# A change to a kernel

A Trainium2 kernel in raw Bass. Each change is traced through the code before it is run; then its result is given, and at the end why.

## The inputs

From the reference program:

~~~python
kernel_name = 'mk_macaron_d1_jaxref_r8_43d6f5'
~~~

The reference program's inputs, by name, type and shape:

~~~text
L0_attn_x: float32 [4, 1024, 256]
L0_attn_w_q: float32 [256, 256]
L0_attn_w_k: float32 [256, 256]
L0_attn_w_v: float32 [256, 256]
L0_attn_w_o: float32 [256, 256]
L0_attn_gate: float32 [1]
L0_attn_memories: float32 [4, 256, 256]
L0_attn_memory_norms: float32 [4, 256]
L0_ffn_w_gate: float32 [1024, 256]
L0_ffn_w_up: float32 [1024, 256]
L0_ffn_w_down: float32 [256, 1024]
~~~

## The kernel

This version passes the check below. Parts that the changes do not touch are left out, as marked.

~~~python
from contextlib import ExitStack
import concourse.bass as bass
from concourse import mybir
F32 = mybir.dt.float32
F32R = mybir.dt.float32r
BF16 = mybir.dt.bfloat16
ALU = mybir.AluOpType
ACT = mybir.ActivationFunctionType
AX = mybir.AxisListType
P = 128
B, S, D, F = 4, 1024, 256, 1024
HEADS, HD, MEM = 16, 16, 4
# ... lines 13 to 15 left out
CW = CT * P
CHUNKS = TILES // CT
DK = D // P
# ... lines 19 to 21 left out
GROUPS, GH = 4, 4
# ... lines 23 to 34 left out
    def __init__(self, sem, credit=0, step=1):
        self.sem, self.credit, self.step = sem, credit, step
    def after(self, i):
        return (i + (self.credit + 1)) * self.step
# ... lines 39 to 41 left out
def quads():
    out = []
    for qc, kbs in enumerate(((0, 1, 2, 3), (4, 0, 5, 1, 6, 2, 7, 3))):
        for kb in kbs:
            q0 = max(qc * CW, kb * P)
            out.append((qc, kb, (qc + 1) * CW - q0, kb >= qc * CT))
    return out
QUADS = quads()
NQ = len(QUADS)
FIRST_QUAD, LAST_QUAD = (0, CT), (CT - 1, NQ - 1)
DIAG = [sum(q[3] for q in QUADS[:i]) for i in range(NQ)]
# ... lines 53 to 67 left out
def masked_by_dve(G, u):
    in_front = G == 0 or G == 1 and u < NU0
# ... lines 70 to 78 left out
def timeline(next1, next2):
    walk1 = [(1, u) for u in range(NU0, NU)] * next1 + [(2, u) for u in range(NU0)] * next2
    walk2 = []
    for i in range(1, NQ + next1):
        walk2 += [("scores2", i, 0), ("scores2", i, 1), ("pv", i - 1)]
        if i == MAX0 and next1:
            walk2.append(("maxrows", 1, 0))
    walk2 += [("pv", NQ - 1)] * (not next1)
    if not next1:
        for phase, quad in enumerate(BEGIN):
            walk2.insert(walk2.index(("scores2", quad, 0)), ("begin", phase))
        walk2.insert(-1, ("begin", len(BEGIN)))
# ... lines 91 to 95 left out
    read, probs = [900, 1800], {0: 2500}
    while walk2 or units < len(walk1):
        ready = ring[-RING]
        if walk2:
# ... lines 100 to 102 left out
            elif step[0] == "pv":
                ready = max(probs[step[1]], o_free if step[1] in FIRST_QUAD else 0)
            elif step[0] == "begin":
                ready = t
            elif units < RING:
# ... lines 108 to 124 left out
        if step[0] == "scores2":
            _, _, w, diag = QUADS[step[1] % NQ]
# ... lines 127 to 133 left out
        elif step[0] == "pv":
            t += 4 * QUADS[step[1]][2] * PE_COL + 60
            if step[1] in LAST_QUAD:
                act = max(act, t + HOP) + CW * ACT_COL + ACT_STEP
                o_free = act + HOP
        elif step[0] == "begin":
# ... lines 140 to 168 left out
        for step, _, n in steps:
# ... lines 170 to 187 left out
def build(nc, x, wg, wu, wd, wq, wk, wv, wo, memT, norms, gate, out):
    ctx = ExitStack()
    with ctx:
        def sem(name):
            return ctx.enter_context(nc.semaphore(name))
        def sb(name, shape, dt=F32, where=ctx):
            return where.enter_context(nc.sbuf_tensor(name, shape, dt))
# ... lines 195 to 214 left out
        xT = pair("xT", [P, DK, CW])
# ... lines 216 to 257 left out
        with ExitStack() as r:
# ... lines 259 to 265 left out
            Osb = sb("Osb", [P, 2, CW], F32, r)
            den = sb("den", [P, HEADS * S // P], F32, r)
            with ExitStack() as f2:
                oT = pair("oT", [P, DK, CW], f2)
                o_in = sb("o_in", [P, 2, DK, CW], F32, f2)
                gated2 = sb("gated2", [P, 2, CW], F32, f2)
            slot(1)
            PT = sb("PT", [P, 2 * GH, CW], F32, r)
# ... lines 274 to 281 left out
        bank = [ctx.enter_context(nc.psum_tensor(f"bank{i}", [P, CW], F32)) for i in range(4)]
# ... lines 283 to 292 left out
        class Ln:
            def __init__(self, tag, xT):
                self.xT = xT
# ... lines 296 to 298 left out
                self.xn_done, self.xTr_done = sem("xn_done" + tag), sem("xTr_done" + tag)
                self.xh_done, self.xl_done = sem("xh_done" + tag), sem("xl_done" + tag)
        ln_f, ln_p = Ln("_f", xT), Ln("_p", xTp)
        class Ffn:
            def __init__(self, tag):
# ... lines 304 to 312 left out
                if self.second:
                    self.o_in = Tally(sem("o_in_done"), 0, 16)
                    self.o_div = Tally(sem("o_div"))
                    self.oh, self.ol = Tally(sem("oh")), Tally(sem("ol"))
# ... lines 317 to 321 left out
        ffn1, ffn2 = Ffn("1"), Ffn("2")
# ... lines 323 to 334 left out
        raw_ready, raw_step = Tally(sem("raw_ready")), sem("raw_step")
        rawT_done, raw_turned = Tally(sem("rawT_done")), Tally(sem("raw_turned"))
        rel_ready, rexp_done, rmax_done = Tally(sem("rel_ready")), Tally(sem("rexp_done")), Tally(sem("rmax_done"))
        am_ready, am_done = Tally(sem("am_ready")), Tally(sem("am_done"), 2)
        am_step = sem("am_step")
        scaled_done, sum_step, sum_done = Tally(sem("scaled_done")), sem("sum_step"), Tally(sem("sum_done"), 2)
        stack_in = [Tally(sem(f"stack_in{g}"), 0, 16 * 18) for g in range(GROUPS)]
        v_in = [Tally(sem(f"v_in{g}"), 0, 16) for g in range(GROUPS)]
        k_ones = [sem(f"k_ones{g}") for g in range(GROUPS)]
        ones_ok, ones_out = sem("ones_ok"), sem("ones_out")
        s_ready, ring_free = Tally(sem("s_ready")), Tally(sem("ring_free"))
        slots_ok, mx_done = sem("slots_ok"), Tally(sem("mx_done"))
        st_ready, p_done = Tally(sem("st_ready")), Tally(sem("p_done"), 2)
        masked, pv_done = Tally(sem("masked")), Tally(sem("pv_done"), 2)
        mT_ready = Tally(sem("mT_ready"), 1)
        mh_done = Tally(sem("mh_done"))
        neg_done, neg_rest = Tally(sem("neg_done")), sem("neg_rest")
        mm_done, ml_done = Tally(sem("mm_done")), Tally(sem("ml_done"))
        mrow_in = [Tally(sem(f"mrow_in{i}"), 1, 16 * 3) for i in range(2)]
        o_out = Tally(sem("o_out"), 1)
        O_out = [Tally(sem(f"O_out{qc}"), 1, 16) for qc in range(2)]
        def apart(eng):
            eng.nop(nofuse=True)
        def dve_stats(dve, ln, n, chunk):
            if not first(n):
                dve.wait_ge(ln.mv_done, n * CT)
                dve.wait_ge(ln.ve_done, n)
                apart(dve)
            for t in range(CT):
                if first(n) and t % 2 == 0:
                    dve.wait_ge(x0_in[t // 2], 16)
                dve.bn_stats(ln.stats[:, t, :], X[:, chunk * CT + t, :]).then_inc(ln.st_done, 1)
            for t in range(CT):
                dve.wait_ge(ln.st_done, n * CT + (t + 1))
                apart(dve)
                dve.bn_aggr(ln.mv[:, t, :], ln.stats[:, t, :]).then_inc(ln.mv_done, 1)
        def pool_rstd(pool, ln, n):
            pool.wait_ge(ln.mv_done, n * CT + CT)
            if not first(n):
                pool.wait_ge(ln.rs_done, n)
            apart(pool)
            pool.tensor_scalar(ln.veps[:, :], ln.mv[:, :, 1], LN_EPS, None, ALU.add).then_inc(ln.ve_done, 1)
            pool.wait_ge(ln.ve_done, n + 1)
            if not first(n):
                pool.wait_ge(ln.xn_done, n * CT)
            pool.tensor_tensor(ln.rstd[:, :], ln.veps[:, :], neg_half[:, :], ALU.pow).then_inc(ln.rs_done, 1)
        def dve_norm(dve, ln, n, chunk):
            dve.wait_ge(ln.rs_done, n + 1)
            if not first(n):
                dve.wait_ge(ln.xTr_done, n * DK)
            for t in range(CT):
                dve.tensor_scalar(xn[:, t, :], X[:, chunk * CT + t, :], ln.mv[:, t, 0:1], ln.rstd[:, t:t + 1],
                                  ALU.subtract, ALU.mult).then_inc(ln.xn_done, 1)
        def pe_xT(pe, ln, n, at):
            pe.wait_ge(ln.xn_done, n * CT + CT)
            if not first(n):
                pe.wait_ge(ln.xl_done, n * DK)
            for k in range(DK):
                for t in range(CT):
                    last = pe.transpose(at[k][:, t * P:(t + 1) * P], xn[:, t, k * P:(k + 1) * P], ident[:, :])
                last.then_inc(ln.xTr_done, 1)
        def pe_first_xT(pe):
            for _ in range(WARM):
                pe.matmul(bank[3][:, 0:P], ident[:, :], ident[:, :], start=True, stop=True)
            for t in range(CT):
                pe.wait_ge(ln_f.xn_done, t + 1)
                for k in range(DK):
                    last = pe.transpose(bank[k][:, t * P:(t + 1) * P], xn[:, t, k * P:(k + 1) * P], ident[:, :])
                    if t == CT - 1:
                        last.then_inc(ln_f.xTr_done, 1)
        def pe_first_up(pe):
            for w, dst, ready, free in ((wgs, half(0), ffn1.g_ready, ffn1.silu_done),
                                        (wus, half(2), ffn1.u_ready, ffn1.mul_done)):
                pe.wait_ge(free.sem, free.after(-2))
                for n, (a, b, k) in enumerate(((0, 0, 0), (1, 0, 0), (0, 0, 1), (1, 0, 1), (0, 1, 0), (0, 1, 1))):
                    pe.wait_ge(*((ln_f.xl_done, k + 1) if b else (ln_f.xh_done, k + 1)))
                    last = pe.matmul(dst, w[a][:, k, 0:P], xT[b][:, k, :], start=n == 0, stop=n == 2 * 3 - 1)
                last.then_inc(ready.sem, 1)
        def act_xT(act, ln, n, at):
# ... lines 414 to 419 stand in the diff
                dve.tensor_tensor(ln.xT[1][:, k, :], at[k][:, :], ln.xT[0][:, k, :].bitcast(F32),
                                  ALU.subtract).then_inc(ln.xl_done, 1)
        def products(pe, dst, w, x_, wi, xi, nk):
            n = 0
            for k in range(nk):
                for a, b in ((0, 0), (0, 1), (1, 0)):
                    last = pe.matmul(dst, wi(w[a], k), xi(x_[b], k), start=n == 0, stop=n == 3 * nk - 1)
                    n += 1
            return last
        def up_bank(f, c, j):
            if f.second and first(c) and j == 0:
                return bank[3][:, :], bank[0][:, :]
            return half(j % 2), half(2 + j % 2)
        def pe_up(pe, f, c, j):
            i = c * FK + j
            g_bank, u_bank = up_bank(f, c, j)
            for w, dst, ready, free in ((wgs, g_bank, f.g_ready, f.silu_done),
                                        (wus, u_bank, f.u_ready, f.mul_done)):
                pe.wait_ge(free.sem, free.after(i - 2))
                products(pe, dst, w, xT, lambda a, k: a[:, k, j * P:(j + 1) * P],
                         lambda a, k: a[:, k, :], DK).then_inc(ready.sem, 1)
        def pe_ffn_up(pe, f, c, more):
            for j in range(1 if first(c) else 0, FK):
                pe_up(pe, f, c, j)
        def pe_down(pe, f, c, t, dst):
            for j in range(FK):
                if t == 0:
                    pe.wait_ge(f.lo_done.sem, f.lo_done.after(c * FK + j))
                for n, (a, b) in enumerate(((0, 0), (0, 1), (1, 0))):
                    last = pe.matmul(dst, gT[a][:, j, t * P:(t + 1) * P], wds[b][:, j, :],
                                     start=j == 0 and n == 0, stop=j == FK - 1 and n == 2)
            last.then_inc(f.d_ready.sem, 1)
        def pe_ffn_down(pe, f, c, t):
            pe.wait_ge(f.x_done.sem, f.x_done.after(f.down_at(c) + t - 2))
            pe_down(pe, f, c, t, bank[2 + t % 2][:, 0:D])
        def proj_bank(c, t):
            return bank[(0 if t % 2 else 3) if first(c) else 2 + t % 2]
        def pe_proj(pe, f, c):
            for t in range(CT):
                dst = proj_bank(c, t)[:, 0:D]
                pe.wait_ge(f.x_done.sem, f.x_done.after(f.proj_at(c) + t - 2))
                pe.wait_ge(f.ol.sem, f.ol.after(c * DK + (DK - 1)))
                products(pe, dst, oT, wos, lambda a, k: a[:, k, t * P:(t + 1) * P],
                         lambda a, k: a[:, k, :], DK).then_inc(f.d_ready.sem, 1)
        def pe_ffn(pe, f, c, n_next):
            pe_ffn_up(pe, f, c, n_next is not None)
            if n_next is not None:
                pe_proj(pe, f, c + 1)
            for t in range(CT):
                if n_next is not None and t == CT - 1:
                    pe_xT(pe, ln_f, n_next, bank)
                pe_ffn_down(pe, f, c, t)
        def act_silu(act, f, c, j):
            i = c * FK + j
            act.wait_ge(f.g_ready.sem, f.g_ready.after(i))
            free = f.mul_done if f.second else f.lo_done
            act.wait_ge(free.sem, free.after(i - 2))
            act.activation(silu[:, j % 2, :], up_bank(f, c, j)[0], ACT.Silu).then_inc(f.silu_done.sem, 1)
        def act_hi(act, f, c, j):
            act.wait_ge(f.mul_done.sem, f.mul_done.after(c * FK + j))
            if j == 0:
                act.wait_ge(f.d_ready.sem, f.d_ready.after(c * 2 * CT + (CT - 1) if f.second else c * CT - 1))
            act.activation(gT[0][:, j, :], f.gated[:, j % 2, :], ACT.Copy).then_inc(f.hi_done.sem, 1)
        def act_ffn(act, f, c, n_next):
            for j in range(FK):
                act_silu(act, f, c, j)
                if j:
                    act_hi(act, f, c, j - 1)
                if n_next is not None and j == 4:
                    act_proj(act, f, c + 1)
            act_hi(act, f, c, FK - 1)
            if n_next is not None:
                act_xT(act, ln_f, n_next, bank)
        def act_proj(act, f, c):
            for k in range(DK):
                act.wait_ge(f.o_div.sem, f.o_div.after(c * DK + k))
                act.activation(oT[0][:, k, :], o_in[:, 0, k, :], ACT.Copy).then_inc(f.oh.sem, 1)
        def dve_proj_div(dve, f, c):
            dve.wait_ge(f.o_in.sem, f.o_in.after(c * 2 * HEADS + (2 * HEADS - 1)))
            for k in range(DK):
                dve.scalar_tensor_tensor(o_in[:, 0, k, :], o_in[:, 0, k, :], g_loc[:, 0:1], o_in[:, 1, k, :],
                                         ALU.mult, ALU.mult).then_inc(f.o_div.sem, 1)
# ... lines 502 to 504 left out
        def dve_proj_lo(dve, f, c):
            for k in range(DK):
                dve.wait_ge(f.oh.sem, f.oh.after(c * DK + k))
                dve.tensor_tensor(oT[1][:, k, :], o_in[:, 0, k, :], oT[0][:, k, :].bitcast(F32),
# ... lines 509 to 521 left out
        def dve_ffn(dve, f, c, n_next, next_chunk):
# ... lines 523 to 530 left out
            if n_next is not None:
                dve_residual(dve, f, next_chunk, f.proj_at(c + 1), 1.0)
                dve.wait_ge(f.x_done.sem, f.x_done.after(f.proj_at(c + 1) + (CT - 1)))
                dve_stats(dve, ln_f, n_next, next_chunk)
                dve_down(dve, f, c, (0, 1))
                dve_norm(dve, ln_f, n_next, next_chunk)
                dve_down(dve, f, c, (2,))
                dve_xT(dve, ln_f, n_next, bank)
# ... lines 539 to 541 left out
        def dve_down(dve, f, c, ts):
            for t in ts:
                i = f.down_at(c) + t
                dve.wait_ge(f.d_ready.sem, f.d_ready.after(i))
                dve.scalar_tensor_tensor(X[:, c * CT + t, :], bank[2 + t % 2][:, 0:D], 0.5,
# ... lines 547 to 551 left out
        def pool_ffn(pool, f, c, n_next):
            for j in range(FK):
                pool_lo(pool, f, c, j)
            if n_next is not None:
                pool_rstd(pool, ln_f, n_next)
        LAST = CHUNKS - 1
        tail_bank = [half(i) for i in range(4)]
        main_bank = [bank[i][:, :] for i in range(4)]
# ... lines 560 to 583 left out
        ring_at = [bank[0], bank[1], bank[3]]
# ... lines 585 to 593 left out
        def max_rows(eng, b, g, i):
            G = b * GROUPS + g
            for s, done in enumerate((mh_done, mm_done, ml_done)):
                eng.wait_ge(done.sem, done.after(2 * G + i))
# ... lines 598 to 602 left out
        def _(sp):
# ... lines 604 to 657 left out
            def load(b, g):
# ... lines 659 to 662 left out
                for i in range(6):
                    rows = slice(i * HD, (i + 1) * HD)
                    for qc in range(2):
                        sp.dma_start(Q[g][rows, qc, :, :], rows_of(q_parts, Q_ROWS[i], qc * CW, CW)).then_inc(done, 16)
# ... lines 667 to 687 left out
            for t in O_out:
                t.give(sp)
            def load_o(b, cc):
                sp.wait_ge(r_out.sem, r_out.after(b))
                for head in range(HEADS):
                    rows = slice(head % (HEADS // DK) * HD, (head % (HEADS // DK) + 1) * HD)
                    cols = slice(cc * CW, (cc + 1) * CW)
                    sp.dma_start(o_in[rows, 0, head // (HEADS // DK), :],
                                 o_dram[b, head // GH, head % GH, 0, :, cols]).then_inc(ffn2.o_in.sem, 16)
                    sp.dma_start(o_in[rows, 1, head // (HEADS // DK), :],
                                 r_dram[b, head, cols].partition_broadcast(HD)).then_inc(ffn2.o_in.sem, 16)
            def load_sums(b):
                for t in O_out:
# ... lines 701 to 710 left out
            def store_o(G, qc):
                sp.wait_ge(o_out.sem, o_out.after(2 * G + qc))
                sp.dma_start(o_dram[G // GROUPS, G % GROUPS, :, :, :, qc * CW:(qc + 1) * CW].rearrange(
                    "h r e q -> (h r e) q"), Osb[:, qc, :]).then_inc(O_out[qc].sem, 16)
            def core_turn(b, last=False):
                plan = turns(last)
                for g in range(GROUPS):
                    G = b * GROUPS + g
                    if G:
                        store_o(G - 1, 1)
                    if first(G):
                        max_rows(sp, *after_groups(b, g, 1), 0)
                    if not (last and g > 0):
                        if not first(G):
                            sp.wait_ge(pv_done.sem, pv_done.after(G * NQ - 1))
                        load(*after_groups(b, g, 3))
                    if not first(G) and not (last and g == GROUPS - 1):
# ... lines 728 to 732 left out
                    elif b and g == 1:
                        store_sums(b - 1)
                    store_o(G, 0)
                    if not (last and g == GROUPS - 1):
                        max_rows(sp, *after_groups(b, g, 1), 1)
                    else:
                        sp.wait_ge(ffn2.ol.sem, ffn2.ol.after(DK - 1))
# ... lines 740 to 750 left out
            def ffn2_pair(b, last=False):
                for cc in range(2):
                    c = b * 2 + cc
                    if not last:
                        sp.wait_ge(ffn2.ol.sem, ffn2.ol.after((c + 1) * DK + (DK - 1)))
# ... lines 756 to 759 left out
                    for t in range(0, CT, n):
                        tiles = slice(c * CT + t, c * CT + t + n)
                        sp.wait_ge(ffn2.x_done.sem, ffn2.x_done.after(ffn2.down_at(c) + t + n - 1))
                        sp.dma_start(out_v[:, tiles, :], X[:, tiles, :]).then_inc(ffn2.stored, 16)
            for b in range(B):
                ffn2_pair(b, b == B - 1)
            sp.wait_ge(ffn2.stored, 16 * (CHUNKS - 1 + CT))
        @block.gpsimd
        def _(pool):
# ... lines 769 to 777 left out
            pool_rstd(pool, ln_f, 0)
            for t in (ffn1.lo_done, ffn2.lo_done, pl_done, sl_done):
# ... lines 780 to 791 left out
            for c in range(CHUNKS):
# ... lines 793 to 795 left out
                for j in range(FK):
# ... lines 797 to 810 left out
                    if j == 2 and c < LAST:
                        pool_rstd(pool, ln_f, c + 1)
# ... lines 813 to 856 left out
            def causal(G, i, pair):
                if QUADS[i % NQ][3]:
                    pool.wait_ge(p_done.sem, p_done.after((G * NQ + i) * 2 + pair))
# ... lines 860 to 864 left out
            def core_turn(b, last=False):
                plan = turns(last)
                for g in range(GROUPS):
                    G = b * GROUPS + g
                    for step, a, n in plan[g]:
                        if step == "scores2":
                            causal(G, *a)
                        elif step == "maxrows":
                            row_parts(*after_groups(b, g, a[0]), a[1])
                        elif step == "begin" and a[0] == 2:
                            pool_rstd(pool, ln_f, CHUNKS)
# ... lines 876 to 898 left out
            for c in range(CHUNKS - 1):
                pool_ffn(pool, ffn2, c, c + (CHUNKS + 1))
            pool_ffn(pool, ffn2, CHUNKS - 1, None)
        @block.scalar
        def _(act):
            for t in (ffn1.silu_done, ffn2.silu_done):
# ... lines 905 to 978 left out
                act.activation(rawT_sb[:, :], raw_bank(k)[0:MEM, :], ACT.Copy,
                               accum_out=sums[:, k % 2:k % 2 + 1]).then_inc(rawT_done.sem, 1)
            def memory_softmax(b):
                act.wait_ge(rmax_done.sem, rmax_done.after(b))
                act.activation(rexp[:, :], rel[:, :], ACT.Exp, bias=rmax[:, 0:1],
                               accum_out=rsum[:, 0:1]).then_inc(rexp_done.sem, 1)
            up_part(0)
            act_xT(act, ln_f, 0, bank)
            for c in range(CHUNKS):
                k = c - 1
                for j in range(FK):
                    act_silu(act, ffn1, c, j)
                    if j:
                        act_hi(act, ffn1, c, j - 1)
                    if c == 0:
                        weights(j)
                    if k == 0 and j < CT:
                        memories_wo(j)
                    if k >= 0:
                        if j == 3:
                            act_xT(act, ln_p, k, xT_bank(k))
                        elif j == 4:
                            queries(k)
                        elif j == 5:
                            values(k, (0, 1))
                        elif j == 6:
                            values(k, (2, 3))
                            high(k, 2)
                            high(k, 3)
                act_hi(act, ffn1, c, FK - 1)
                if c < LAST:
                    act_xT(act, ln_f, c + 1, main_bank[0:2])
                if k >= 0:
                    norms_T(k)
                    middle(k, 2)
                    middle(k, 3)
                if c == 0:
                    act.activation(gate_e[:, :], gate_sb[:, :], ACT.Exp, scale=-1.0).then_inc(gate_step, 1)
                if k >= 0 and k % 2:
                    memory_softmax(k // 2)
            act_xT(act, ln_p, LAST, xT_bank(LAST))
            queries(LAST)
            values(LAST, range(CT))
            keys(LAST)
            norms_T(LAST)
            memory_softmax(B - 1)
            def memory_scale(t):
                act.wait_ge(am_ready.sem, am_ready.after(((B - 1) * BT + t) * 2 + 1))
                act.wait_ge(sum_done.sem, sum_done.after(t - 2))
                for m in (2, 3):
                    act.activation(scaled(t, m), mem_bank(B - 1, t)[1][:, m % 2 * D:(m % 2 + 1) * D], ACT.Copy,
                                   scale=coef[:, t, m:m + 1]).then_inc(scaled_done.sem, 1)
            act.wait_ge(ffn1.d_ready.sem, ffn1.d_ready.after(CHUNKS * CT - 1))
            act.wait_ge(raw_step, B * RAW)
            for t in range(BT):
                memory_scale(t)
            p_done.give(act)
            o_out.give(act)
            def negated_rows(b, g, i, n):
                m = 2 * (b * GROUPS + g) + i
                act.wait_ge(mT_ready.sem, mT_ready.after(m))
                act.wait_ge(ml_done.sem, ml_done.after(m - 2))
                act.activation(mx_rest[:, i, :], ring_at[ring_bank(n)][0:MX, 0:P], ACT.Copy,
                               scale=-1.0).then_inc(neg_done.sem, 1)
            def exps(G, i, pair):
                w = QUADS[i % NQ][2]
                if pair == 0:
                    act.wait_ge(pv_done.sem, pv_done.after(G * NQ + i - 2))
                act.wait_ge(st_ready.sem, st_ready.after((G * NQ + i) * 2 + pair))
                st = big[pair][:, :].rearrange("p (h q) -> p h q", h=2)
                h0 = (i % 2) * GH + 2 * pair
                act.activation(PT[:, h0:h0 + 2, 0:w], st[:, :, 0:w], ACT.Exp, scale=SCALE).then_inc(p_done.sem, 1)
            def core_turn(b, last=False):
                plan = turns(last)
                for g in range(GROUPS):
                    G = b * GROUPS + g
                    for step, a, n in plan[g]:
                        if step == "maxrows":
# ... lines 1057 to 1067 stand in the diff
                            act.activation(Osb[:, qc, :], bank[2][:, :], ACT.Copy).then_inc(o_out.sem, 1)
            act.wait_ge(sum_done.sem, sum_done.after(BT - 1))
            exps(0, 0, 0)
            exps(0, 0, 1)
# ... lines 1072 to 1077 stand in the diff
        @block.vector
        def _(dve):
            for f in (ffn1, ffn2):
                f.mul_done.give(dve)
                f.x_done.give(dve)
            def up_part(i):
                cols = slice(i * UW, (i + 1) * UW)
                for n, (w, raw) in enumerate(((wgs, wg_raw), (wus, wu_raw))):
                    dve.wait_ge(up_hi, 2 * i + n + 1)
                    dve.tensor_tensor(w[1][:, :, cols], raw[:, :, cols], w[0][:, :, cols].bitcast(F32),
                                      ALU.subtract).then_inc(up_lo, 1)
            def weights(j):
                if j < UP - 1:
                    up_part(j + 1)
                if j == 3:
                    for i in range(2):
                        rows = slice(i * FK // 2, (i + 1) * FK // 2)
                        dve.wait_ge(wd_hi, i + 1)
                        dve.tensor_tensor(wds[1][:, rows, :], wd_raw[:, rows, :], wds[0][:, rows, :].bitcast(F32),
                                          ALU.subtract).then_inc(wd_lo, 1)
            def late_weights(t):
                if t < 2:
                    m = slice(t * MEM // 2, (t + 1) * MEM // 2)
                    dve.wait_ge(sp_hi, 2)
                    dve.tensor_tensor(memTs[1][:, m, :, :], memT_raw[:, m, :, :], memTs[0][:, m, :, :].bitcast(F32),
                                      ALU.subtract).then_inc(sp_lo, 1)
                if t == 1:
                    dve.tensor_tensor(wos[1][:, :, :], wqkvo_raw[:, 3, :, :], wos[0][:, :, :].bitcast(F32),
                                      ALU.subtract).then_inc(sp_lo, 1)
                for i in ((), (), (0, 1), (2,))[t]:
                    w = (wqs, wks, wvs)[i]
                    dve.wait_ge(sp_hi, 3 + i)
                    dve.tensor_tensor(w[1][:, :, :], wqkvo_raw[:, i, :, :], w[0][:, :, :].bitcast(F32),
                                      ALU.subtract).then_inc(sp_lo, 1)
                if t == 3:
                    dve.wait_ge(sp_hi, 6)
                    dve.tensor_tensor(nrm[1][:, :, :], nrm_raw[:, :, :], nrm[0][:, :, :].bitcast(F32),
                                      ALU.subtract).then_inc(sp_lo, 1)
            def memories_wo(j):
                for i in (2 * j, 2 * j + 1):
                    dve.wait_ge(mwo_hi, i + 1)
                    at = (slice(None), i // MEM, slice((i % MEM) * D, (i % MEM + 1) * D))
                    dve.tensor_tensor(mwo[1][at], main_bank[i % 2][:, 0:D], mwo[0][at].bitcast(F32),
                                      ALU.subtract).then_inc(mwo_lo.sem, 1)
            def gates():
                dve.wait_ge(gate_step, 1)
                dve.tensor_scalar(gate_d[:, :], gate_e[:, :], 1.0, None, ALU.add).then_inc(gate_step, 1)
                dve.wait_ge(gate_step, 2)
                dve.reciprocal(g_mem[:, :], gate_d[:, :]).then_inc(gate_step, 1)
                dve.wait_ge(gate_step, 3)
                dve.tensor_scalar(g_loc[:, :], g_mem[:, :], -1.0, 1.0, ALU.mult, ALU.add).then_inc(gate_step, 1)
                dve.wait_ge(gate_step, 4)
            for t in (mwo_lo, rest_done, sf_done, am_done):
                t.give(dve)
            def residual_stats(c, t):
                dve.wait_ge(ffn1.d_ready.sem, ffn1.d_ready.after(c * CT + t))
                tile = X[:, c * CT + t, :]
                dve.scalar_tensor_tensor(tile, down_bank(t), 0.5, tile, ALU.mult, ALU.add).then_inc(ffn1.x_done.sem, 1)
                if c and t == 0:
                    dve.wait_ge(ln_p.mv_done, c * CT)
                    dve.wait_ge(ln_p.ve_done, c)
                dve.wait_ge(ffn1.x_done.sem, ffn1.x_done.after(c * CT + t))
                dve.bn_stats(ln_p.stats[:, t, :], tile).then_inc(ln_p.st_done, 1)
                dve.wait_ge(ln_p.st_done, c * CT + t + 1)
                dve.bn_aggr(ln_p.mv[:, t, :], ln_p.stats[:, t, :]).then_inc(ln_p.mv_done, 1)
            def project_norm(k):
                if k < LAST:
                    dve.wait_ge(ln_f.xTr_done, (k + 2) * DK)
                dve_norm(dve, ln_p, k, k)
            def low(k, o):
                dve.wait_ge(ph_done.sem, ph_done.after(k * 4 + o))
                dve.wait_ge(pl_done.sem, pl_done.after(k * 4 + (o - 2)))
                dve.tensor_tensor(rest[:, o % 2, :], qk_bank(k, o), part[0][:, o % 2, :],
                                  ALU.subtract).then_inc(rest_done.sem, 1)
            def q_min(k, o):
                dve.wait_ge(ph_done.sem, ph_done.after(k * 4 + o))
                dve.wait_ge(sl_done.sem, sl_done.after(k * DK + (o - DK)))
                apart(dve)
# ... lines 1156 to 1223 left out
            dve_stats(dve, ln_f, 0, 0)
            dve_norm(dve, ln_f, 0, 0)
            up_part(0)
            dve_xT(dve, ln_f, 0, bank)
            for c in range(CHUNKS):
                k = c - 1
                for j in range(FK):
# ... lines 1231 to 1235 left out
                    if k >= 0 and j == 0:
                        if k % 2 == 0 and k:
                            memory_weights(k // 2 - 1)
                        project_norm(k)
                    if k >= 0 and j == 3:
                        dve_xT(dve, ln_p, k, xT_bank(k))
                    if c >= 3 and j < CT:
                        memory_add((c - 3) // 2, (c - 3) % 2 * CT + j)
                    if k >= 0 and j == 4:
                        queries(k)
                    if k == 0 and j < CT:
                        memories_wo(j)
                    if j == 2 and c < LAST:
                        dve.wait_ge(*(x1_in, 16) if c == 0 else (xr_in, 16 * (CHUNKS - 2)))
                        dve_stats(dve, ln_f, c + 1, c + 1)
                    if j == 5 and c < LAST:
                        if k >= 0:
                            dve.wait_ge(ln_p.xTr_done, (k + 1) * DK)
                        dve_norm(dve, ln_f, c + 1, c + 1)
                    if k >= 0 and j == 6:
                        low(k, 2)
                        low(k, 3)
                dve.wait_ge(ffn1.hi_done.sem, ffn1.hi_done.after(c * FK + FK - 1))
                dve.tensor_tensor(gT[1][:, FK - 1, :], ffn1.gated[:, (FK - 1) % 2, :], gT[0][:, FK - 1, :].bitcast(F32),
                                  ALU.subtract).then_inc(last_lo, 1)
                if c < LAST:
                    dve_xT(dve, ln_f, c + 1, main_bank[0:2])
                for t in range(CT):
                    if k >= 0 and k % 2 and t == 1:
                        raw_sums(k)
                    residual_stats(c, t)
                    if c == 0:
                        late_weights(t)
                    if k >= 0 and t == 1:
                        raw_clip(k)
                    if k >= 0 and k % 2 and t == 2:
                        relevance(k // 2)
            def row_max(b, g, u, n, done):
                G = b * GROUPS + g
                qt, h, nh, _, _, slot = UNITS[u]
                s = ring_at[ring_bank(n)][:, :].rearrange("p (h k) -> p h k", h=nh)
                col = qt // CT * MX + h * CT + qt % CT
                dve.wait_ge(s_ready.sem, s_ready.after(G * NU + u))
                if masked_by_dve(G, u):
                    for j in range(GH):
                        last = dve.tensor_tensor_reduce(s[:, j, :], s[:, j, :], mask_f[:, :], 1.0, -3.0e38,
                                                        ALU.add, ALU.max,
                                                        part_mx[:, g % 2, col + j * CT:col + j * CT + 1, slot])
                    last.then_inc(ring_free.sem, 1)
                else:
                    dve.tensor_reduce(part_mx[:, g % 2, col:col + (nh - 1) * CT + 1:CT, slot], s, AX.X,
                                      ALU.max).then_inc(ring_free.sem, 1)
                if u in (NU0 - 1, NU - 1):
                    i = int(u == NU - 1)
                    dve.wait_ge(*done)
                    if not first(G) and not first(G - 1):
                        dve.wait_ge(mT_ready.sem, mT_ready.after(2 * (G - 2) + i))
                    cols = slice(i * MX, (i + 1) * MX)
                    dve.tensor_reduce(rmx[:, g % 2, cols], part_mx[:, g % 2, cols, :], AX.X,
                                      ALU.max).then_inc(mx_done.sem, 1)
            def core_maxrows(b, g, i, n):
                m = 2 * (b * GROUPS + g) + i
                s = ring_at[ring_bank(n)][0:MX, 0:P]
                dve.wait_ge(mrow_in[i].sem, mrow_in[i].after(b * GROUPS + (g - 1)))
                dve.wait_ge(mT_ready.sem, mT_ready.after(m))
                apart(dve)
                dve.tensor_scalar(mx_part[0][:, i, :], s, -1.0, None, ALU.mult).then_inc(mh_done.sem, 1)
                dve.wait_ge(mh_done.sem, mh_done.after(m))
                dve.scalar_tensor_tensor(mx_rest[:, i, :], s, -1.0, mx_part[0][:, i, :], ALU.mult,
                                         ALU.subtract).then_inc(ring_free.sem, 1)
            def core_turn(b, last=False):
                plan = turns(last)
                for g in range(GROUPS):
                    if b and g == 1:
                        dve_sums(dve, b - 1)
                    for step, a, n in plan[g]:
                        if step == "scores1":
                            row_max(*after_groups(b, g, a[0]), a[1], n, ring_done(b, n))
# ... lines 1314 to 1328 stand in the diff
                        row_max(0, *a, n, ring_done(0, n))
                    else:
                        core_maxrows(0, *a, n)
            dve.wait_ge(ffn1.d_ready.sem, ffn1.d_ready.after(CHUNKS * CT - 1))
            dve.memset(part_mx[:, :, :, :], -3.0e38).then_inc(slots_ok, 1)
            dve.wait_ge(slots_ok, 1)
            project_norm(LAST)
            memory_add(B - 2, CT)
            memory_add(B - 2, CT + 1)
            dve_xT(dve, ln_p, LAST, xT_bank(LAST))
            memory_add(B - 2, CT + 2)
            queries(LAST)
            start(START[:EARLY])
            memory_add(B - 2, CT + 3)
            start(START[EARLY:2 * EARLY])
            low(LAST, 2)
            low(LAST, 3)
            start(START[2 * EARLY:3 * EARLY])
            raw_sums(LAST)
            raw_clip(LAST)
            relevance(B - 1)
            start(START[3 * EARLY:4 * EARLY])
            memory_weights(B - 1)
            for t in range(BT):
                memory_add_half(t)
                start(beside_half(t, 0))
                start(beside_half(t, 1))
            start(REST)
            dve.wait_ge(mask_f_ok, 2)
            for b in range(B):
                core_turn(b, b == B - 1)
            for c in range(CHUNKS - 1):
                dve_ffn(dve, ffn2, c, c + (CHUNKS + 1), c + 1)
            dve_ffn(dve, ffn2, CHUNKS - 1, None, None)
        @block.tensor
        def _(pe):
            pe.wait_ge(consts, 4)
            for f in (ffn1, ffn2):
                f.d_ready.give(pe)
            def weights(j):
                if j % (FK // UP) == 0:
                    pe.wait_ge(up_lo, 2 * (j // (FK // UP)) + 2)
            def memories_wo(j):
                pe.wait_ge(sp_lo, 3)
                for i in (2 * j, 2 * j + 1):
                    dk, m = i // MEM, i % MEM
                    pe.wait_ge(mwo_lo.sem, mwo_lo.after(i - 2))
                    products(pe, main_bank[i % 2][:, 0:D], memTs, wos,
                             lambda a, k: a[:, m, k, dk * P:(dk + 1) * P],
                             lambda a, k: a[:, k, :], DK).then_inc(mwo_ready.sem, 1)
            def project(k, o):
                w = wqs if o < DK else wks
                products(pe, qk_bank(k, o), w, xTp, lambda a, kk: a[:, kk, (o % DK) * P:(o % DK + 1) * P],
                         lambda a, kk: a[:, kk, :], DK).then_inc(qk_ready.sem, 1)
            def queries(k):
                pe.wait_ge(ln_p.xl_done, (k + 1) * DK)
                project(k, 0)
                project(k, 1)
            def keys(k):
                project(k, 2)
                project(k, 3)
            def values(k):
                for t in range(CT):
                    if k == LAST and t == 2:
                        pe.wait_ge(rest_done.sem, rest_done.after(k * 4))
                        pe.wait_ge(sf_done.sem, sf_done.after(k * DK))
                    products(pe, v_bank(k, t), xTp, wvs, lambda a, kk: a[:, kk, t * P:(t + 1) * P],
                             lambda a, kk: a[:, kk, :], DK).then_inc(v_ready.sem, 1)
            def norms_T(k):
                if k < LAST:
                    pe.wait_ge(rest_done.sem, rest_done.after(k * 4 + 2))
                pe.wait_ge(sl_done.sem, sl_done.after(k * DK + 1))
                products(pe, raw_bank(k)[0:MEM, :], nrm, sig, lambda a, kk: a[:, kk, :],
                         lambda a, kk: a[:, kk, k % 2 * CW:(k % 2 + 1) * CW], DK).then_inc(raw_ready.sem, 1)
            def norms_turned(k):
                pe.wait_ge(rawT_done.sem, rawT_done.after(k))
                apart(pe)
                for t in range(CT):
# ... lines 1407 to 1424 left out
            for c in range(CHUNKS):
                k = c - 1
                if c:
                    pe.wait_ge(ln_f.xl_done, (c + 1) * DK)
                mb, m0 = (c - 3) // 2, (c - 3) % 2 * CT
                for j in range(FK):
# ... lines 1431 to 1442 left out
                    if c >= 3:
                        if j == 0:
                            memory_tile(mb, m0)
                        elif j == 1:
                            memory_tile(mb, m0 + 1)
                        elif j == 2:
                            added(mb, m0)
                            memory_tile(mb, m0 + 2)
                        elif j == 3:
# ... lines 1452 to 1475 left out
                if c < LAST:
                    pe_xT(pe, ln_f, c + 1, main_bank[0:2])
                if k >= 0:
                    norms_T(k)
                for t in range(CT):
                    if t >= 2:
                        pe.wait_ge(ffn1.x_done.sem, ffn1.x_done.after(c * CT + t - 2))
                    elif k >= 0:
# ... lines 1484 to 1486 left out
                    if k >= 0 and t == 1:
                        if c < LAST:
                            pe.wait_ge(ln_f.xl_done, (c + 2) * DK)
# ... lines 1490 to 1492 left out
            def tail(start):
# ... lines 1494 to 1521 left out
                for t in range(BT):
                    if t == 1:
                        pe.wait_ge(raw_step, B * RAW - 3)
                    elif t > 1:
# ... lines 1526 to 1532 left out
            pv_done.give(pe)
# ... lines 1534 to 1552 left out
            def scores2(b, g, i, pair):
                n = ((b * GROUPS + g) * NQ + i) * 2 + pair
                b, g = after_groups(b, g, i // NQ)
                qc, kb, w, _ = QUADS[i % NQ]
                G = b * GROUPS + g
                if i % NQ == 0 and pair == 0:
                    pe.wait_ge(k_ones[g], 16)
                if i % NQ in FIRST_QUAD and pair == 0:
                    pe.wait_ge(mrow_in[qc].sem, mrow_in[qc].after(G))
                pe.wait_ge(p_done.sem, p_done.after(n - 2))
                for j in range(2):
                    h = 2 * pair + j
                    last = pe.matmul(big[pair][:, j * CW:j * CW + w], K[g][0:ROWS, h, kb * P:(kb + 1) * P],
                                     Q[g][0:ROWS, qc, h, CW - w:CW], start=True, stop=True)
                last.then_inc(st_ready.sem, 1)
            def pv(b, g, i):
                qc, kb, w, diag = QUADS[i]
                G = b * GROUPS + g
                if i == 0:
                    pe.wait_ge(v_in[g].sem, v_in[g].after(b))
                if i in FIRST_QUAD:
                    pe.wait_ge(o_out.sem, o_out.after(2 * G + qc - 1))
                if diag:
                    pe.wait_ge(masked.sem, masked.after((G * NDIAG + DIAG[i]) * 2 + 1))
                else:
                    pe.wait_ge(p_done.sem, p_done.after((G * NQ + i) * 2 + 1))
                for h in range(GH):
                    last = pe.matmul(bank[2][h * VW:(h + 1) * VW, CW - w:CW], Vg[g][:, kb, h * VW:(h + 1) * VW],
                                     PT[:, (i % 2) * GH + h, 0:w], start=i in FIRST_QUAD, stop=i in LAST_QUAD)
                last.then_inc(pv_done.sem, 1)
# ... lines 1583 to 1585 left out
            def core_turn(b, last=False):
                plan = turns(last)
                for g in range(GROUPS):
                    for step, a, n in plan[g]:
# ... lines 1590 to 1592 left out
                        elif step == "scores2":
                            scores2(b, g, *a)
                        elif step == "pv":
                            pv(b, g, a[0])
                        elif step == "maxrows":
                            s = next_bank(b, n)
                            core_maxrows(*after_groups(b, g, a[0]), a[1], s)
                        elif step == "begin":
                            if a[0] == 1:
                                pe.wait_ge(*ring_done(b, count(plan) - 1))
                                pe_proj(pe, ffn2, 0)
                            elif a[0] == 3:
                                pe_xT(pe, ln_f, CHUNKS, bank)
                            elif a[0] == 4:
                                pe.wait_ge(ln_f.xl_done, (CHUNKS + 1) * DK)
                                pe_up(pe, ffn2, 0, 0)
# ... lines 1609 to 1623 left out
            pe.wait_ge(p_done.sem, p_done.after(2 * B * GROUPS * NQ - 1))
            pe.wait_ge(o_out.sem, o_out.after(2 * B * GROUPS - 1))
            for c in range(CHUNKS - 1):
                pe.wait_ge(ln_f.xl_done, c * DK + (CHUNKS + 1) * DK)
                pe_ffn(pe, ffn2, c, c + (CHUNKS + 1))
            pe.wait_ge(ln_f.xl_done, 2 * CHUNKS * DK)
            pe_ffn(pe, ffn2, CHUNKS - 1, None)
# ... lines 1631 to 1640 left out
    data = dict(
        x=np.asarray(L0_attn_x).reshape(TOK, D),
        wg=by_partition(np.asarray(L0_ffn_w_gate).T), wu=by_partition(np.asarray(L0_ffn_w_up).T),
        wd=by_partition(np.asarray(L0_ffn_w_down).T),
        wq=by_partition(np.asarray(L0_attn_w_q).T), wk=by_partition(np.asarray(L0_attn_w_k).T),
        wv=by_partition(np.asarray(L0_attn_w_v).T), wo=by_partition(np.asarray(L0_attn_w_o).T),
# ... lines 1647 to 1660 left out
~~~

## The check

Each version is built for the chip and then run in the instruction-level simulator with its race detector on. The run must end, and the outputs must be finite and agree with the reference within bounds. A version can fail by a data race, a semaphore race, a deadlock, NaN or inf, wrong values, a read of memory that it has not written, or a refusal by the build. The simulator fills memory that was never written with NaN and refuses most reads of bytes that still belong to an earlier tile.

## Change 1, to the kernel above

~~~diff
--- before.py
+++ after.py
@@ -414,6 +414,8 @@
             for k in range(DK):
                 act.wait_ge(ln.xTr_done, n * DK + (k + 1))
                 act.activation(ln.xT[0][:, k, :], at[k][:, :], ACT.Copy).then_inc(ln.xh_done, 1)
+        def dve_evicts(G):
+            return G == B * GROUPS - 1
         def dve_xT(dve, ln, n, at):
             for k in range(DK):
                 dve.wait_ge(ln.xh_done, n * DK + (k + 1))
@@ -1057,11 +1059,7 @@
                             negated_rows(*after_groups(b, g, a[0]), a[1], n)
                         elif step == "scores2":
                             exps(G, *a)
-                        elif step == "begin" and a[0] == 0:
-                            act_proj(act, ffn2, 0)
-                        elif step == "begin" and a[0] == 3:
-                            act_xT(act, ln_f, CHUNKS, bank)
-                        elif step == "pv" and a[0] in LAST_QUAD:
+                        elif step == "pv" and a[0] in LAST_QUAD and not dve_evicts(G):
                             qc = LAST_QUAD.index(a[0])
                             act.wait_ge(pv_done.sem, pv_done.after(G * NQ + a[0]))
                             act.wait_ge(O_out[qc].sem, O_out[qc].after(G - 1))
@@ -1072,6 +1070,7 @@
             for b in range(B):
                 core_turn(b, b == B - 1)
             act.preload_act_table(ACT.Silu)
+            act.wait_ge(pv_done.sem, pv_done.after(B * GROUPS * NQ - 1))
             for c in range(CHUNKS - 1):
                 act_ffn(act, ffn2, c, c + (CHUNKS + 1))
             act_ffn(act, ffn2, CHUNKS - 1, None)
@@ -1314,15 +1313,27 @@
                         elif step == "begin":
                             if a[0] == 0:
                                 dve_proj_div(dve, ffn2, 0)
+                                for k in range(DK):
+                                    dve.wait_ge(ffn2.o_div.sem, ffn2.o_div.after(k))
+                                    dve.tensor_copy(oT[0][:, k, :], o_in[:, 0, k, :]).then_inc(ffn2.oh.sem, 1)
                                 dve_proj_lo(dve, ffn2, 0)
                             elif a[0] == 1:
                                 dve.wait_ge(sum_done.sem, sum_done.after(BT - 1))
                                 dve_residual(dve, ffn2, 0, 0, 1.0)
                                 dve.wait_ge(ffn2.x_done.sem, ffn2.x_done.after(CT - 1))
                                 dve_stats(dve, ln_f, CHUNKS, 0)
+                            elif a[0] == 2:
                                 dve_norm(dve, ln_f, CHUNKS, 0)
                             elif a[0] == 3:
+                                for k in range(DK):
+                                    dve.wait_ge(ln_f.xTr_done, CHUNKS * DK + (k + 1))
+                                    dve.tensor_copy(xT[0][:, k, :], bank[k][:, :]).then_inc(ln_f.xh_done, 1)
                                 dve_xT(dve, ln_f, CHUNKS, bank)
+                        elif step == "pv" and a[0] in LAST_QUAD and dve_evicts(b * GROUPS + g):
+                            G, qc = b * GROUPS + g, LAST_QUAD.index(a[0])
+                            dve.wait_ge(pv_done.sem, pv_done.after(G * NQ + a[0]))
+                            dve.wait_ge(O_out[qc].sem, O_out[qc].after(G - 1))
+                            dve.tensor_copy(Osb[:, qc, :], bank[2][:, :]).then_inc(o_out.sem, 1)
             def start(steps):
                 for step, a, n in steps:
                     if step == "scores1":
~~~

### Trace

1. Hunks in order.
   - Hunk 1 adds `dve_evicts(G)`, true only for `G == B * GROUPS - 1` = 15.
   - Hunk 2 removes from ACT's `core_turn` the "begin" 0 (`act_proj`, writes `oT[0]`, increments `oh`) and "begin" 3 (`act_xT`, reads `bank[0..1]`, writes `xT[0]`, increments `xh_done`). It also skips ACT's `Osb` eviction from `bank[2]` for G=15.
   - Hunk 3 adds an ACT wait on the final `pv_done` before `act_ffn`.
   - Hunk 4 gives DVE those copies, the `Osb` eviction with `o_out`, and moves `dve_norm` from "begin" 1 to "begin" 2.

2. Names and scope. `dve_evicts` is in `build`'s scope, above the engine blocks. In DVE's `core_turn`, `G` becomes a local, but the test uses `b * GROUPS + g`, so nothing reads `G` unbound. ACT's `G` is set by `G = b * GROUPS + g`. The `pv` steps carry `a[0]`, as PE's `pv(b, g, a[0])` shows. `LAST_QUAD` is (3, 11), as CT = 4 and NQ = 12.

3. "begin" 0 on DVE. For k = 0 and 1, `o_div.after(k)` is k+1, met by `dve_proj_div` just above. The copy then writes `oT[0][:, k, :]` from `o_in[:, 0, k, :]`. Is the same-engine read-after-write covered? The Trainium skill's VectorE page says the DRAIN does not make it safe, so a semaphore is needed. The printed `o_div` wait supplies it, and `dve_proj_lo` waits `f.oh.after(k)` before it reads `oT[0]`.

4. Does anything still touch the memory under `oT`? It belongs to `f2`, whose space is taken again after that stack closes, by `slot(1)`. `dve_proj_div` waits `f.o_in.after(31)` for chunk 0, so DVE follows SP's loads into the same stack's `o_in`. The conditions before those loads are left out. ACT's old copy depended on the same chain through `o_div`, with no other printed wait, and DVE already wrote `oT[1]` on this chain. `PT` comes after `slot(1)`: `oT`, `o_in` and `gated2` are 8 + 8 + 4 = 20 KiB, and `Q[g]` rows of 2·4·512 bf16 and `K[g]` rows of 4·1024 bf16 are 8 KiB each and `Vg[g]` 4 KiB, so `PT` lies past them. No new overlap appears.

5. Does `oh` get increments from two engines without order? DVE makes counts 1 and 2. ACT's next is in `act_proj(act, f, 1)`, after `o_div.after(DK + k)` = 3 or 4. DVE reaches those only after `dve_proj_lo` for chunk 0 waited `oh` at 1 and 2. The two sets are ordered. That same chain orders ACT's later write of `oT[0]` after DVE's. PE's projection reads are behind `ol`, and DVE's "begin" 1 residual consumes them before the next `o_div`.

6. `dve_norm` moved. At "begin" 1 DVE makes `dve_stats`. Pool runs `pool_rstd(pool, ln_f, CHUNKS)` at its "begin" 2, which waits `mv_done` from those. DVE at "begin" 2 waits `rs_done` at n+1. PE at "begin" 3 waits `xn_done`. Each wait points to an earlier or equal phase: DVE stats, Pool, DVE norm, PE transpose. Pool's earlier `causal` steps wait for `p_done`, whose `exps` wait for PE steps earlier in the plan. No cycle.

7. "begin" 3 on DVE. `ln_f.xTr_done` at CHUNKS·DK + 1, then + 2, arrives from `pe_xT`. The copy reads `bank[k]`, fp32 PSUM, one input, and writes SBUF `xT[0]`; this is legal for VectorE. Then `dve_xT` waits `xh_done` n·DK + k + 1 before reading `xT[0]`. Old readers of `xT` are PE's ffn1 matmuls and DVE's own `dve_xT`; DVE had waited `ffn1.d_ready.after(CHUNKS * CT - 1)` before the core. The wait closes the write-after-read.

8. Dtype of the copies. The `.bitcast(F32)` reads suggest the pair is F32R, although `pair` is left out. DVE already produces `xT[1]` and `oT[1]` in the same pair with `tensor_tensor`, so DVE output to this dtype is in use. Were the copy's rounding different from ACT's, the low part is computed as source minus the stored high part, so the pair still carries the value to about the split's accuracy. The Trainium skill does not say how either engine rounds here, so a small doubt remains.

9. `xh_done` ordering. ACT's earlier increments reach CHUNKS·DK; DVE's two begin after `xTr_done`, which PE raises after `xl_done` at n·DK, itself after those. ACT resumes in `act_ffn` with n = CHUNKS + 1, needing a later `xTr_done`, after `pe_xT` waits `xl_done` at (CHUNKS+1)·DK. Ordered on both sides.

10. The eviction, first trip: a[0] = 3, qc = 0, G = 15. DVE waits `pv_done` for 15·12+3, then `O_out[0].after(14)`, the store of G=14's half. It copies `bank[2]` to `Osb[:, 0, :]` and increments `o_out`. Is DVE's overwrite of ACT's old `Osb` ordered? The `O_out` wait says SP's DMA has finished reading it. Last trip: a[0] = 11, qc = 1, `O_out[1].after(14)`; SP's `store_o(G - 1, 1)` stands at the head of group 15's turn.

11. `o_out` from two engines. ACT's last is for G=14, qc=1. PE's `pv(…, 0)` of G=15 waits `o_out.after(2·15 − 1)`, so that increment has landed before the `pv_done` on which DVE evicts. The second DVE increment follows PE's wait at quad 4, `o_out.after(30)`. Waits by SP and PE see one ordered sequence.

12. Could DVE now block PE? PE's quad 4 needs DVE's eviction at the `pv` 3 step. Everything DVE runs before it lies earlier in the same plan: "begin" 0 needs `o_in`, and "begin" 1 needs PE's projection from the same phase. If `o_in` were loaded behind `store_o(15, 0)` on SP while "begin" 0 preceded `pv` 3, ACT's old `act_proj` would have waited on `o_div` ahead of its own eviction too, the same cycle. The change brings no new edge there. At the end `("begin", 4)` is before the last `pv`; PE needs `xl_done` from DVE's "begin" 3, earlier than DVE's final wait. That closes too.

13. PSUM neighbours. The projection for chunk 0 uses `bank[3]` and `bank[0]`, and `pe_up(…, 0, 0)` likewise. DVE's eviction uses `bank[2]`, and ACT's first Silu reads `bank[3]`. PE's ffn2 work is behind `o_out.after(2 * B * GROUPS - 1)`. The PSUM page's bank rule is kept.

14. ACT's lost waits. Its `pv_done` knowledge is restored by `pv_done.after(B * GROUPS * NQ - 1)` ahead of `act_ffn`, so writes of `silu` and `gT` still follow the last PV reads. The lost `xTr_done` and `o_div` waits are subsumed by `g_ready`, which comes after `xl_done`. The lost `O_out` wait guarded only `Osb`, which ACT no longer writes.

15. Weighing. No fault was found in order, bank use or semaphore counts. The riskiest new access is DVE's `Osb` write for G=15, closed by `dve.wait_ge(O_out[qc].sem, O_out[qc].after(G - 1))` and the `pv_done` wait before it. Residual risk lies in unseen aliasing and the copy's rounding. The forecast is a pass.

Verdict before the run: it passes the check (chance of passing: 86 in 100).

### Result

The version passed the check. It also gave the right result on a Trainium2 chip.

## Why change 1 passed

A near version read memory that it had not written, or went out of bounds:

~~~text
RuntimeError: Attempt to read data for sbuf tensor PT (id: 94) accessed memory that's potentially conflicting with
  - silu (line 194, 
~~~

From that version to this one:

~~~diff
--- before.py
+++ after.py
@@ -1071,4 +1071,5 @@
                 core_turn(b, b == B - 1)
             act.preload_act_table(ACT.Silu)
+            act.wait_ge(pv_done.sem, pv_done.after(B * GROUPS * NQ - 1))
             for c in range(CHUNKS - 1):
                 act_ffn(act, ffn2, c, c + (CHUNKS + 1))
~~~

The easiest place to break is ACT's first Silu of ffn2. `walk2.insert(-1, ("begin", len(BEGIN)))` puts `pe_up(pe, ffn2, 0, 0)` before the last `pv`. So `g_ready` can release `act_silu` while `pv` of quad 11, group 15, still reads `PT`. The message names the pair: the refused read of `PT` conflicts with `silu`, whose bytes overlap. The layout lines are left out.

Before the change, ACT's own eviction held it back: for G = 15 and a[0] = 11 it waited `pv_done.after(191)`. The `and not dve_evicts(G)` skip removes that wait with the copy. The last `exps` supplies only index 11 − 2 = 9 of group 15, which is 189. PE's order adds quad 10 through `g_ready`, and quad 11 stays open.

The near version lacks `act.wait_ge(pv_done.sem, pv_done.after(B * GROUPS * NQ - 1))`. Its index is 16 · 12 − 1 = 191, the removed wait's index, and with credit 2 the value is 194. The `pv` matmul carries that increment, and the PSUM page states that engine-attached updates fire on completion. The deciding rule comes from code and message: `silu` must not be written until the last read of `PT` is done.

The trace in hindsight. The forecast was right, and step 14 decided it: it paired the removed eviction wait with the new `pv_done` wait and named `silu` against the last PV reads. It did not name `PT` as the overlapped tensor, and step 15 ranked the `Osb` write as riskiest although the near run failed at `PT` and `silu`.

Step 13 is false in "PE's ffn2 work is behind `o_out.after(2 * B * GROUPS - 1)`": `pe_proj(pe, ffn2, 0)` and `pe_up(pe, ffn2, 0, 0)` run in phases 1 and 4, before that wait.

Step 4's placement of `PT` past the `Q[g]` and `K[g]` bytes rests on left-out allocations. Step 12's SP order is partly left out. The pass and the correct chip result settle the copy-rounding doubt for these inputs.

To carry over. When work that contains a wait moves from one engine to another, check whether the first engine's later writes to reused SBUF relied on that wait, especially where a later phase's first matmul is issued before the old phase's last read.
